# A change to a kernel

A Trainium2 kernel in raw Bass. Each change is traced through the code before it is run; then its result is given, and at the end why.

## The inputs

The reference program's inputs, by name, type and shape:

~~~text
x: float32 [4, 512, 1024]
ctx_4096: float32 [4, 64, 1024]
g_xattn: float32 [1]
g_ffn: float32 [1]
L0_xattn_Wq: float32 [1024, 4096]
L0_xattn_bq: float32 [4096]
L0_xattn_Wkv: float32 [1024, 2048]
L0_xattn_bkv: float32 [2048]
L0_xattn_Wo: float32 [4096, 1024]
L0_xattn_bo: float32 [1024]
L0_ffn_w12: float32 [2048, 1024]
L0_ffn_b12: float32 [2048]
L0_ffn_w3: float32 [1024, 1024]
L0_ffn_b3: float32 [1024]
~~~

## The kernel

This version passes the check below. Parts that the changes do not touch are left out, as marked.

~~~python
from contextlib import ExitStack
import numpy as np
import concourse.bass as bass
from concourse import mybir
F32 = mybir.dt.float32
F32R = mybir.dt.float32r
ALU = mybir.AluOpType
ACT = mybir.ActivationFunctionType
AX = mybir.AxisListType
P = 128
BATCH, SEQ, HID = 4, 512, 1024
KEYS = 64
HEADS, GROUPS, HDIM = 32, 8, 128
GH = HEADS // GROUPS
T = SEQ // P
SG = 4
SH = HEADS // SG
NK = SH * KEYS
KC = NK // P
MC = HID // P
# ... lines 21 to 23 left out
FF = 1024
FC = FF // P
PASSES = 2
HALF = 512
# ... lines 28 to 33 left out
WARM_UPS = 24
W_RING = 2
V_SLOTS = 5
M_SLOTS = 3
M0_SLOTS = 5
L2_ORDER = (0, 2, 1, 3)
L2_STEPS = (3, 4, 7, 8)
GENS = 3
GEN = 8
BLOCKS = GENS * GEN
HC = MC // 2
L_SLOTS = 12
R_SLOTS = 9
RES = 8
# ... lines 48 to 58 stand in the diff
         (6, 4, 6, 4), (6, 4, 6, 4), (8, 8, 0, 8), (0, 8, 0, 8))
def ln1(b):
    return 0 if b == 0 else 2 * b - 1
def ln2(b):
    return 2 * b + 2 if b < BATCH - 1 else 2 * BATCH - 1
def key_turns(sg):
    return [("M", sg, h, c) for h in range(SH) for c in range(MC // 2)]
def value_turns(sg):
    return [("V", sg, k, half, b) for k in range(KC) for half in range(2) for b in range(BATCH)]
def token_turns(which, b, t):
    return [(which, b, t, half) for half in range(2)]
def attend_turns(n):
    return [("A", n, half) for half in range(2)]
def with_bias(turns):
# ... lines 73 to 78 left out
def woven_parts():
# ... lines 80 to 82 left out
    for n, (m0, v0, m1, v1) in enumerate(WEAVE):
        for part, (m, v) in enumerate(((m0, v0), (m1, v1))):
# ... lines 85 to 90 left out
def token_step(n):
    b, at = divmod(n, SG * T)
    if at in L2_STEPS and 1 <= b < BATCH:
        return "L2", b - 1, L2_ORDER[L2_STEPS.index(at)]
    first = n - (SG * T - 2)
    b, t = divmod(first, SG * T)
    if first >= 0 and t < T and b + 1 < BATCH:
        return "L1", b + 1, t
    return None
def bank_turns():
# ... lines 101 to 114 left out
    for k in range(NS + 2):
        for i, turn in enumerate(WOVEN.get((k, 0), ())):
# ... lines 117 to 123 left out
        for i, turn in enumerate(WOVEN.get((k, 1), ())):
            put(turn, i % 5)
    for t in L2_ORDER:
        for turn in token_turns("L2", BATCH - 1, t):
# ... lines 128 to 130 left out
AT = {turn: n for n, turn in enumerate(TURNS)}
WOVEN_AT = {}
for _n in range(len(WEAVE)):
    for _part in range(2):
        for _turn in WOVEN[_n, _part]:
            if _turn[0] != "C":
                WOVEN_AT[_turn] = len(WOVEN_AT)
def by_act(turn):
    if turn in WOVEN_AT:
        return WOVEN_AT[turn] % 2 == 0
    return turn[0] in ("K", "M", "L1", "L2")
# ... lines 142 to 156 left out
def build(nc, x, ctx_t, g_xattn, g_ffn, wq_t, bq, wkv, bkv, wo, bo, w12, b12, w3, b3, ident_in, out):
    with ExitStack() as stack:
        sem = lambda name: stack.enter_context(nc.semaphore(name))
        bank = lambda name: stack.enter_context(nc.psum_tensor(name, [P, HALF], F32))
        KB = 1024
# ... lines 162 to 164 left out
        def at(name, shape, dt, offset):
            size = 4 * int(np.prod(shape[1:]))
            assert offset + size <= SIZE, name
            return nc.alloc_sbuf_tensor_at(name, shape, dt, offset=base + offset)
# ... lines 169 to 178 left out
        x2s = at("x2s", [P, 2, 2, HC, P], F32, 168 * KB)
# ... lines 180 to 188 left out
        wo_ring = at("wo_ring", [P, W_RING, 2, HALF], F32, 152 * KB)
        m_stage = [at(f"m_stage{s}", [P, BATCH - 1, MC // 2, KEYS], F32, (160, 163, 194)[s] * KB)
                   for s in range(M_SLOTS)]
        v_stage = [at(f"v_stage{s}", [P, HALF], F32, (166 + 2 * s) * KB) for s in range(V_SLOTS)]
# ... lines 193 to 199 left out
        ctx_lo = at("ctx_lo", [P, MC, CTX], F32R, 72 * KB)
        kv_out = at("kv_out", [P, KVJ, CTX], F32, 144 * KB)
        blank = at("blank", [P, P], F32, 160 * KB)
        l_at = [128 + 4 * s for s in range(4)] + [96 + 4 * s for s in range(4)] + [176 + 4 * s for s in range(4)]
        l_hi = [at(f"l_hi{s}", [P, HC, P], F32R, l_at[s] * KB) for s in range(L_SLOTS)]
        l_raw = [at(f"l_raw{s}", [P, HC, P], F32, (l_at[s] + 2) * KB) for s in range(L_SLOTS)]
        l_lo = [at(f"l_lo{s}", [P, HC, P], F32R, (l_at[s] + 2) * KB) for s in range(L_SLOTS)]
        r_at = (112, 0, 16, 64, 80, 32, 48, 160, 144)
        r_hi = [at(f"r_hi{s}", [P, HC, HALF], F32R, r_at[s] * KB) for s in range(R_SLOTS)]
        r_raw = [at(f"r_raw{s}", [P, HC, HALF], F32, (r_at[s] + 8) * KB) for s in range(R_SLOTS)]
        r_lo = [at(f"r_lo{s}", [P, HC, HALF], F32R, (r_at[s] + 8) * KB) for s in range(R_SLOTS)]
        w3_mix = at("w3_mix", [P, 6, HALF], F32, 48 * KB)
        resid = at("resid", [P, RES, HALF], F32, 64 * KB)
# ... lines 213 to 225 stand in the diff
        b12_sb = small("b12_sb", [P, 2 * FC])
        gates = small("gates", [P, 2])
        tanh_g = small("tanh_g", [P, 2])
        stats = small("stats", [P, T, 2, 6])
        mean_var = small("mean_var", [P, 2, T, 2])
        var_eps = small("var_eps", [P, 2, T])
        rstd = small("rstd", [P, 2, T])
        shift = small("shift", [P, 2, T])
        row_max = small("row_max", [P, 2, SH])
        row_sum = small("row_sum", [P, 2, SH])
        t1_sb = small("t1_sb", [P, HC, P])
        ps_w = [bank("ps_w0"), bank("ps_w1")]
        ps_o = [bank("ps_o0"), bank("ps_o1")]
# ... lines 239 to 242 left out
        block_banks = ((ps_s[0], ps_s[1], ps_t[1]), (ps_o[0], ps_o[1], ps_t[0]))
# ... lines 244 to 248 left out
        r_dram = nc.dram_tensor("r_scratch", (GENS, PRODUCTS, P, HC, HALF), F32, kind="Internal").ap()
        h_dram = nc.dram_tensor("h_scratch", (PASSES, 2, T, P, FC, P), F32, kind="Internal").ap()
# ... lines 251 to 287 left out
        right_in = [sem(f"right_in{j}") for j in range(PRODUCTS)]
        h_stored = [sem("h_stored0"), sem("h_stored1")]
# ... lines 290 to 295 left out
        product_done = sem("product_done")
# ... lines 297 to 302 left out
        norm_ready = sem("norm_ready")
# ... lines 304 to 309 left out
        copied = sem("copied")
# ... lines 311 to 330 left out
        sum_made = sem("sum_made")
        h_made = sem("h_made")
        out_made = sem("out_made")
# ... lines 334 to 336 left out
        b3_added = sem("b3_added")
# ... lines 338 to 345 left out
        def norm_turn(event, t):
            return event * T + (L2_ORDER.index(t) if event in second_norms else t)
        def wait_both(eng, turn):
            if by_dve(turn):
                eng.wait_ge(dve_turn, DVE_TURN[turn])
            if by_act(turn):
                eng.wait_ge(act_turn, ACT_TURN[turn])
        def wait_made(eng, turn):
            eng.wait_ge(w_ready, AT[turn] + 1)
        last_key = lambda sg: key_turns(sg)[-1]
        last_value = lambda sg: value_turns(sg)[-1]
        def wait_all(eng, turns):
            for counted, number, taker in ((act_turn, ACT_TURN, by_act), (dve_turn, DVE_TURN, by_dve)):
                taken = [number[turn] for turn in turns if taker(turn)]
                if taken:
                    eng.wait_ge(counted, max(taken))
        def m_store(sg, h, c2):
            return ((sg - 1) * SH + h) * 2 + c2 // 2
        def v_store(sg, k, half, b):
            return ((sg * KC + k) * 2 + half) * (BATCH - 1) + b - 1
        def wq_unit(sg, h):
            return (sg - 1) * SH + h
        def wo_unit(sg, k, half):
            return (sg * KC + k) * 2 + half
        def key_group(sg, h):
            return sg * SH // GH + h // GH
        def value_group(sg, k):
            return sg * SH // GH + 2 * k // GH
        def left_slot(blk, j):
            return (PRODUCTS * blk + L_PLACE[j]) % L_SLOTS
# ... lines 376 to 382 stand in the diff
            eng.wait_ge(b12_out, 16 * pairs)
            eng.wait_ge(b22_out, 32 * pairs)
            eng.wait_ge(t1_out, 16 * pairs)
# ... lines 386 to 391 stand in the diff
            for s in range(M_SLOTS):
                eng.wait_ge(m_stored[s], 16 * len(range(s, M_STORES, M_SLOTS)))
        def wait_v_stored(eng):
            for s in range(V_SLOTS):
                eng.wait_ge(v_stored[s], 16 * len(range(s, V_STORES, V_SLOTS)))
        def wait_m0_stored(eng):
            for s in range(M0_SLOTS):
                eng.wait_ge(m0_stored[s], 16 * len(range(s, SH, M0_SLOTS)))
        def free_m0_stage(eng, h):
            if h >= M0_SLOTS:
                eng.wait_ge(m0_stored[h % M0_SLOTS], 16 * (h // M0_SLOTS))
        def free_m_stage(eng, n):
            if n >= M_SLOTS:
                eng.wait_ge(m_stored[n % M_SLOTS], 16 * (n // M_SLOTS))
            elif n == M_SLOTS - 1:
                eng.wait_ge(bias_added, T)
        def free_v_stage(eng, n):
            if n >= V_SLOTS:
                eng.wait_ge(v_stored[n % V_SLOTS], 16 * (n // V_SLOTS))
        @block.sync
        def _(sp):
            part = MC // CTX_PARTS
            ctx_k = ctx_t.rearrange("p (k c n) -> k p c n", k=CTX_PARTS, c=part)
            for k in range(CTX_PARTS):
                sp.dma_start(ctx_raw[:, k * part:(k + 1) * part, :], ctx_k[k]).then_inc(ctx_in[k], 16)
                if k < 2:
                    cols = slice(k * HALF, (k + 1) * HALF)
# ... lines 419 to 423 left out
            sp.dma_start(b12_sb[:, :], b12).then_inc(consts_in, 16)
# ... lines 425 to 437 left out
            def load_wq(unit):
                sg, h = divmod(unit, SH)
                if unit >= W_RING:
                    before, m = divmod(unit - W_RING, SH)
                    wait_made(sp, ("M", before + 1, m, MC // 2 - 1))
                sp.dma_start(wq_ring[:, unit % W_RING, :], wq_v[sg + 1, h]).then_inc(wq_in[unit % W_RING], 16)
            def load_wo(unit):
                pair, half = divmod(unit, 2)
                sg, k = divmod(pair, KC)
                if unit >= W_RING:
                    before, m = divmod(unit - W_RING, 2 * KC)
                    wait_made(sp, ("V", before, m // 2, m % 2, BATCH - 1))
                cols = slice(half * HALF, (half + 1) * HALF)
# ... lines 451 to 500 left out
            for n in range(len(WEAVE)):
                for part in range(2):
                    for turn in WOVEN[n, part]:
                        if turn[0] == "C":
                            spread_bias(turn[1])
                        elif turn[0] == "M":
                            _, sg, h, c2 = turn
# ... lines 508 to 512 left out
                        else:
                            _, sg, k, half, b = turn
# ... lines 515 to 539 left out
            def load_left(blk):
                if blk >= 1:
                    sp.wait_ge(left_hi_ready, PRODUCTS * blk)
                for n, j in enumerate(RAW_LEFT):
                    row, half = divmod(n, 2)
                    free_left(sp, blk, j)
                    if blk < 2 * GEN:
                        of = w12[blk % GEN + row * FC].rearrange("p (s c n) -> s p c n", s=2, n=P)[half]
                    else:
                        p, u, k = (blk - 2 * GEN) // 4, (blk - 2 * GEN) // 2 % 2, blk % 2
                        sp.wait_ge(h_stored[u], 16 * GEN * (p + 1))
                        of = h_dram[p, u, 2 * k + row, :, half * HC:(half + 1) * HC, :]
                    sp.dma_start(l_raw[left_slot(blk, j)][:, :, :], of).then_inc(left_in[n], 16)
            def load_right(n):
# ... lines 554 to 560 stand in the diff
                    of = r_dram[gen, j]
                sp.dma_start(r_raw[n % R_SLOTS][:, :, :], of).then_inc(right_in[j], 16)
            def load_w3_mix(c):
                if c >= 1:
                    sp.wait_ge(w3_mix_out, 32 * c)
                sp.dma_start(w3_mix[:, 0:4, :].rearrange("p (s u) n -> p s (u n)", s=2), w3_rows[c])\
                    .then_inc(w3_mix_in, 16)
            def load_resid(blk):
                for r in range(4):
                    b, t, half = out_tile(blk, r)
                    n, times = resid_number(blk, r), blk - 2 * GEN
                    if times >= 1:
                        sp.wait_ge(resid_in[r], 16 * times)
                    if times >= 2:
                        sp.wait_ge(out_stored[r], 16 * (times - 1))
                    sp.dma_start(resid[:, n % RES, :], x1_tiles[b, t, :, half * HALF:(half + 1) * HALF])\
# ... lines 577 to 584 left out
            sp.wait_ge(s_ready, NS)
            for n in range(1, 5):
                load_right(n)
            wait_made(sp, ("A", NS - 1, 1))
            sp.wait_ge(s_free, NS)
            load_right(5)
            load_left(1)
            load_right(6)
            for blk in range(1, BLOCKS):
                if blk + 1 < BLOCKS:
                    load_left(blk + 1)
                if blk == 5:
                    wait_x2_mixed(sp, 2 * BATCH)
                    load_right(7)
# ... lines 599 to 609 stand in the diff
                if blk % GEN == GEN - 1 and blk + 1 < BLOCKS:
# ... lines 611 to 617 stand in the diff
        def _(pool):
            nc.gpsimd.memset(blank[:, :], 0.0).then_inc(blank_ready, 1)
            for j in range(KVJ):
                u, g = divmod(j, GROUPS)
                pool.wait_ge(act_turn, ACT_TURN[("K", j)])
                pool.dma_start(kv_dram[u, g], kv_out[:, j, :]).then_inc(kv_stored[u][g], 16)
            pool.wait_ge(tanh_ready, 1)
            def scale_bo(n):
                pool.wait_ge(bo_in, 16 * n)
                nc.gpsimd.tensor_scalar(bo_row[:, :], bo_row[:, :], tanh_g[:, 0:1], None, ALU.mult)\
                    .then_inc(rows_ready, 1)
                pool.wait_ge(rows_ready, n)
            def add_bo(b, t):
                pool.wait_ge(norm_ready, norm_turn(ln1(b), t) + 1)
                nc.gpsimd.tensor_tensor(acc[b % 2][:, t, :], acc[b % 2][:, t, :], bo_row[:, :], ALU.add)\
                    .then_inc(bias_added, 1)
            def add_b3_and_store(b, t):
                pool.wait_ge(norm_ready, norm_turn(ln2(b), t) + 1)
                nc.gpsimd.tensor_tensor(acc[b % 2][:, t, :], acc[b % 2][:, t, :], b3_row[:, :], ALU.add)\
                    .then_inc(b3_added, 1)
                pool.wait_ge(b3_added, b * T + L2_ORDER.index(t) + 1)
                pool.dma_start(x1_tiles[b, t], acc[b % 2][:, t, :]).then_inc(x1_stored[t], 16)
            def mix_x2(b, k):
# ... lines 641 to 643 left out
                pool.wait_ge(act_turn, ACT_TURN[("L2", b, k + 2, 1)])
# ... lines 645 to 686 left out
            for n in range(len(WEAVE)):
                for part in range(2):
                    for turn in WOVEN[n, part]:
                        if turn[0] == "M" and turn[3] % 2 == 1:
                            _, sg, h, c2 = turn
# ... lines 692 to 697 left out
                        if turn[0] == "V" and turn[4] >= 1:
                            _, sg, k, half, b = turn
                            s = v_store(sg, k, half, b) % V_SLOTS
                            wait_both(pool, turn)
                            pool.dma_start(v_dram[b - 1, sg, k, :, half * HALF:(half + 1) * HALF], v_stage[s][:, :])\
# ... lines 703 to 707 left out
            nc.gpsimd.tensor_scalar(b3_row[:, :], b3_row[:, :], tanh_g[:, 1:2], None, ALU.mult)\
# ... lines 709 to 718 left out
            for c in range(HC):
                mix_w3(c)
        @block.tensor
        def _(pe):
            def three_pass(ps, w_hi_ap, w_lo_ap, m_hi_ap, m_lo_ap, first, final, resumed=False):
                pe.matmul(ps, w_hi_ap, m_hi_ap, start=first, stop=False, skip_group_check=resumed)
# ... lines 725 to 750 left out
            def key_product(turn):
                _, sg, h, c2 = turn
# ... lines 753 to 765 left out
            def value_product(turn):
                _, sg, k, half, b = turn
# ... lines 768 to 783 left out
            def transpose_tokens(which, b, t):
                q = norm_turn(ln1(b) if which == "L1" else ln2(b), t)
                pe.wait_ge(norm_ready, q + 1)
                for turn in token_turns(which, b, t):
                    half = turn[3]
                    free_bank(turn)
                    for c in range(4):
                        mm = pe.transpose(on(turn)[:, c * P:(c + 1) * P],
                                          x_norm[:, q % 2, (4 * half + c) * P:(4 * half + c + 1) * P], ident[:, :])
                    mm.then_inc(w_ready, 1)
# ... lines 794 to 818 left out
            def attend(n):
# ... lines 820 to 822 left out
                for turn in attend_turns(n):
                    half = turn[2]
                    cols = slice(half * HALF, (half + 1) * HALF)
# ... lines 826 to 842 left out
            for n in range(NS + 2):
                if n < NS:
                    scores(n)
                for turn in WOVEN.get((n, 0), ()):
                    product(turn)
                if 1 <= n <= NS:
                    transpose_probs(n - 1)
                if token_step(n):
                    transpose_tokens(*token_step(n))
                if n >= 2:
                    attend(n - 2)
                for turn in WOVEN.get((n, 1), ()):
                    product(turn)
# ... lines 856 to 863 stand in the diff
                if j == 0 and blk == 0:
                    pe.wait_ge(s_free, NS)
                    wait_both(pe, last_on_t1)
                if j == 0 and blk == 1:
# ... lines 868 to 890 stand in the diff
            act.dma_start(gates[:, 1:2], g_ffn).then_inc(gates_in, 16)
            def split_wkv_hi(j):
                act.wait_ge(wkv_in[j % KV_RING], 16 * (j // KV_RING + (j % KV_RING > 0)))
                if j >= KV_RING:
                    wait_made(act, ("K", j - KV_RING))
                nc.scalar.activation(wkv_hi[:, j % KV_RING, :], wkv_raw[:, j % KV_RING, :], ACT.Copy)\
                    .then_inc(wkv_hi_ready, 1)
            def take_key_value(j):
                wait_made(act, ("K", j))
                nc.scalar.activation(kv_out[:, j, :], on(("K", j))[:, 0:CTX], ACT.Identity, bias=bkv_sb[:, j:j + 1])\
                    .then_inc(act_turn, 1)
            def root(event):
                act.wait_ge(var_ready, event + 1)
                nc.scalar.activation(rstd[:, event % 2, :], var_eps[:, event % 2, :], ACT.Sqrt).then_inc(std_ready, 1)
            def normalise(event, b, t):
# ... lines 906 to 910 left out
                if q >= 2:
                    before, s = divmod(q - 2, T)
                    which = [(("L1", v) if ln1(v) == before else ("L2", v)) for v in range(BATCH)
                             if before in (ln1(v), ln2(v))][0]
                    wait_made(act, (which[0], which[1], s if which[0] == "L1" else L2_ORDER[s], 1))
                nc.scalar.activation(x_norm[:, q % 2, :], acc[b % 2][:, t, :], ACT.Identity,
                                     bias=shift[:, event % 2, t:t + 1], scale=rstd[:, event % 2, t:t + 1])\
                    .then_inc(norm_ready, 1)
            def tokens_hi(which, b, t):
                for turn in token_turns(which, b, t):
                    half = turn[3]
                    wait_made(act, turn)
                    if which == "L2" and t < 2 and half == 0 and 2 * b + t >= 1:
                        wait_x2_mixed(act, 2 * b + t)
                    if which == "L1":
                        to = x_hi[:, t, 4 * half:4 * half + 4, :]
                    else:
                        to = x2s[:, t // 2, half]
                    nc.scalar.activation(to, on(turn)[:, :].rearrange("p (c n) -> p c n", c=4), ACT.Copy)\
                        .then_inc(act_turn, 1)
            def first_key_product_out(turn):
                _, _, h, c2 = turn
                ps = on(turn)[:, :].rearrange("p (c b m) -> p c b m", c=2, b=BATCH)
                wait_made(act, turn)
                if c2 % 2 == 0:
                    free_m0_stage(act, h)
                    nc.scalar.activation(m0_stage[h % M0_SLOTS][:, :, 2 * c2:2 * c2 + 2, :].rearrange("p b c m -> p c b m"),
                                         ps[:, :, 1:BATCH, :], ACT.Copy)
                nc.scalar.activation(m_hi[:, 2 * c2:2 * c2 + 2, h * KEYS:(h + 1) * KEYS], ps[:, :, 0, :], ACT.Copy)\
                    .then_inc(act_turn, 1)
            def key_product_out(turn):
                _, sg, h, c2 = turn
# ... lines 943 to 947 left out
                nc.scalar.activation(m_raw[:, h, 2 * c2:2 * c2 + 2, :], ps[:, :, 0, :], ACT.Copy)
                free_m_stage(act, n)
                nc.scalar.activation(m_stage[n % M_SLOTS][:, :, c:c + 2, :].rearrange("p b c m -> p c b m"),
                                     ps[:, :, 1:BATCH, :], ACT.Copy).then_inc(act_turn, 1)
            def value_product_out(turn):
                _, sg, k, half, b = turn
                wait_made(act, turn)
                if b == 0:
                    act.wait_ge(v_ready, sg * 4)
                    to = v_raw[:, k, half * HALF:(half + 1) * HALF]
                else:
                    n = v_store(sg, k, half, b)
                    free_v_stage(act, n)
                    to = v_stage[n % V_SLOTS][:, :]
                nc.scalar.activation(to, on(turn)[:, :], ACT.Copy).then_inc(act_turn, 1)
# ... lines 963 to 968 left out
            def split_m_hi(i, piece):
# ... lines 970 to 978 left out
                nc.scalar.activation(m_hi[:, c, :].rearrange("p c (h m) -> p c h m", h=SH),
                                     m_raw[:, :, c, :].rearrange("p h c m -> p c h m"), ACT.Copy)\
                    .then_inc(m_hi_ready, 1)
            def split_v_hi(i, half, piece):
# ... lines 983 to 990 left out
                ks, cols = slice(2 * piece, 2 * piece + 2), slice(half * HALF, (half + 1) * HALF)
                nc.scalar.activation(v_hi[:, ks, cols], v_raw[:, ks, cols], ACT.Copy).then_inc(v_hi_ready, 1)
# ... lines 993 to 995 left out
            def probs_hi(n):
                act.wait_ge(t_ready, n + 1)
                nc.scalar.activation(pt_hi[:, n % 2, :, :].rearrange("p c n -> p (c n)"), ps_t[0][:, :], ACT.Copy)\
                    .then_inc(pt_hi_ready, 1)
            def split_left_hi(blk, j):
                s = left_slot(blk, j)
                if j in (0, 1, 6):
                    act.wait_ge(left_in[RAW_LEFT.index(j)], 16 * (blk + 1))
                else:
                    act.wait_ge(left_mixed, 4 * blk + {2: 1, 5: 2, 3: 3, 4: 4}[j])
                nc.scalar.activation(l_hi[s][:, :, :], l_raw[s][:, :, :], ACT.Copy).then_inc(left_hi_ready, 1)
            def split_right_hi(n):
                s = n % R_SLOTS
                act.wait_ge(right_in[n % PRODUCTS], 16 * (n // PRODUCTS + 1))
                for piece in range(2):
                    cs = slice(2 * piece, 2 * piece + 2)
                    nc.scalar.activation(r_hi[s][:, cs, :], r_raw[s][:, cs, :], ACT.Copy).then_inc(right_hi_ready, 1)
            def split_right_hi_at(blk, place):
                if (blk, place) in R_SPLIT:
                    split_right_hi(R_SPLIT[blk, place])
            for k in range(CTX_PARTS):
                part = slice(k * (MC // CTX_PARTS), (k + 1) * (MC // CTX_PARTS))
                act.wait_ge(ctx_in[k], 16)
                nc.scalar.activation(ctx_hi[:, part, :], ctx_raw[:, part, :], ACT.Copy).then_inc(ctx_hi_ready, 1)
                if k < 2:
                    cols = slice(k * HALF, (k + 1) * HALF)
                    act.wait_ge(wkv0_in[k], 16)
                    nc.scalar.activation(wkv_hi[:, 0, cols], wkv_raw[:, 0, cols], ACT.Copy).then_inc(wkv0_hi_ready, 1)
# ... lines 1024 to 1037 left out
            for turn in key_turns(0):
                first_key_product_out(turn)
                if turn[2] % 2 == 1 and turn[3] == MC // 2 - 1:
                    t = turn[2] // 2
                    tokens_hi("L1", 0, t)
                    if t + 2 < T:
                        normalise(0, 0, t + 2)
            for n in range(NS + 2):
# ... lines 1046 to 1062 left out
                if token_step(n):
                    tokens_hi(*token_step(n))
# ... lines 1065 to 1069 left out
                if soon:
                    normalise(ln1(soon[1]) if soon[0] == "L1" else ln2(soon[1]), soon[1], soon[2])
                if n == NS - 3:
                    for j in range(4):
                        split_left_hi(0, j)
                if n == NS - 2:
                    for j in range(4, PRODUCTS):
                        split_left_hi(0, j)
                if n == NS - 1:
                    split_right_hi(0)
                if n == NS:
                    split_right_hi(1)
                    split_right_hi(2)
                if n == NS + 1:
# ... lines 1084 to 1115 stand in the diff
                act.wait_ge(out_made, n + 1)
                if blk > 2 * GEN:
                    act.wait_ge(out_stored[r], 16 * (blk - 2 * GEN))
                act.dma_start(out_tiles[b, t, :, half * HALF:(half + 1) * HALF], resid[:, n % RES, :])\
                    .then_inc(out_stored[r], 16)
# ... lines 1121 to 1166 stand in the diff
            store_out(BLOCKS - 1, 2)
            store_out(BLOCKS - 1, 3)
            for r in range(4):
                act.wait_ge(out_stored[r], 16 * GEN)
        @block.vector
        def _(dve):
            def split_wkv_lo(j):
                dve.wait_ge(wkv_hi_ready, j)
                s = j % KV_RING
                nc.vector.tensor_tensor(wkv_lo[:, s, :], wkv_raw[:, s, :], wkv_hi[:, s, :].bitcast(F32), ALU.subtract)\
                    .then_inc(wkv_ready, 1)
            def token_stats(b, t):
                for half in range(2):
                    done = nc.vector.bn_stats(stats[:, t, half, :], acc[b % 2][:, t, half * HALF:(half + 1) * HALF])
                return done
            def first_stats(b, t):
                dve.wait_ge(x_in[t], 16 * (b + 1))
                done = token_stats(b, t)
                if t == T - 1:
                    done.then_inc(stats_ready, 1)
            def variances(event):
# ... lines 1188 to 1190 left out
                for t in range(T):
                    done = nc.vector.bn_aggr(mean_var[:, event % 2, t, :],
                                             stats[:, t, :, :].rearrange("p a b -> p (a b)"))
                done.then_inc(stats_ready, 1)
                dve.wait_ge(stats_ready, 2 * event + 2)
                nc.vector.tensor_scalar(var_eps[:, event % 2, :], mean_var[:, event % 2, :, 1], EPS, None, ALU.add)\
                    .then_inc(var_ready, 1)
            def inverse_roots(event):
# ... lines 1199 to 1203 left out
                nc.vector.tensor_tensor(w, r, r, ALU.mult).then_inc(ln_step, 1)
                dve.wait_ge(ln_step, event * LN_STEPS + 2)
                nc.vector.scalar_tensor_tensor(out=w, in0=w, scalar=-0.5, in1=v, op0=ALU.mult, op1=ALU.mult)\
                    .then_inc(ln_step, 1)
                dve.wait_ge(ln_step, event * LN_STEPS + 3)
                nc.vector.scalar_tensor_tensor(out=r, in0=w, scalar=1.5, in1=r, op0=ALU.add, op1=ALU.mult)\
                    .then_inc(ln_step, 1)
                dve.wait_ge(ln_step, event * LN_STEPS + 4)
                nc.vector.scalar_tensor_tensor(out=w, in0=mean_var[:, s, :, 0], scalar=-1.0, in1=r,
                                               op0=ALU.mult, op1=ALU.mult).then_inc(ln_step, 1)
# ... lines 1214 to 1226 left out
            def first_key_product_out(turn):
                _, _, h, c2 = turn
# ... lines 1229 to 1238 left out
            def key_product_out(turn):
                _, sg, h, c2 = turn
# ... lines 1241 to 1249 left out
            def value_product_out(turn):
                _, sg, k, half, b = turn
                wait_made(dve, turn)
                if b == 0:
                    dve.wait_ge(v_ready, sg * 4)
                    to = v_raw[:, k, half * HALF:(half + 1) * HALF]
                else:
                    n = v_store(sg, k, half, b)
                    free_v_stage(dve, n)
                    to = v_stage[n % V_SLOTS][:, :]
                nc.vector.tensor_copy(to, on(turn)[:, :]).then_inc(dve_turn, 1)
# ... lines 1261 to 1275 left out
            def split_v_lo(i, half, piece):
                dve.wait_ge(v_hi_ready, i * 4 + 2 * half + piece + 1)
                ks, cols = slice(2 * piece, 2 * piece + 2), slice(half * HALF, (half + 1) * HALF)
# ... lines 1279 to 1282 left out
            def softmax_start(n):
# ... lines 1284 to 1289 left out
                nc.vector.tensor_tensor(probs[:, n % 3, :], ps_s[n % 2][:, :], sbias[:, i % 2, :], ALU.add)\
# ... lines 1291 to 1296 left out
            def softmax_end(n):
                dve.wait_ge(exped, n + 1)
                nc.vector.tensor_reduce(row_sum[:, n % 2, :], tile(n), AX.X, ALU.add).then_inc(summed, 1)
# ... lines 1300 to 1302 left out
                nc.vector.tensor_tensor(tile(n), tile(n), spread(row_sum[:, n % 2, :]), ALU.mult)\
# ... lines 1304 to 1311 left out
            def accumulate(n, half):
                b, t = n // (SG * T), n % T
                cols = slice(half * HALF, (half + 1) * HALF)
# ... lines 1315 to 1319 left out
                nc.vector.scalar_tensor_tensor(out=acc[b % 2][:, t, cols], in0=on(("A", n, half))[:, :],
                                               scalar=tanh_g[:, 0:1], in1=acc[b % 2][:, t, cols],
                                               op0=ALU.mult, op1=ALU.add).then_inc(dve_turn, 1)
            def second_stats(b, t):
                dve.wait_ge(dve_turn, DVE_TURN[("A", (b + 1) * SG * T - T + t, 1)])
                done = token_stats(b, t)
                if t == T - 1:
                    done.then_inc(stats_ready, 1)
            def mix_left(blk):
# ... lines 1329 to 1337 left out
                nc.vector.tensor_tensor(s1, a21, a22, ALU.add).then_inc(left_mixed, 1)
# ... lines 1339 to 1343 left out
            def split_left_lo(blk, j):
                s = left_slot(blk, j)
                dve.wait_ge(left_hi_ready, PRODUCTS * blk + j + 1)
                nc.vector.tensor_tensor(l_lo[s][:, :, :], l_raw[s][:, :, :], l_hi[s][:, :, :].bitcast(F32),
                                        ALU.subtract).then_inc(left_ready, 1)
# ... lines 1349 to 1355 left out
            def split_right_lo_at(blk, place):
                if (blk, place) in R_SPLIT:
                    split_right_lo(R_SPLIT[blk, place])
            for k in range(CTX_PARTS):
# ... lines 1360 to 1363 left out
                if k < 2:
                    cols = slice(k * HALF, (k + 1) * HALF)
# ... lines 1366 to 1384 left out
            for n in range(NS + 2):
# ... lines 1386 to 1429 left out
                if n == NS - 3:
                    for j in range(4):
                        split_left_lo(0, j)
                if n == NS - 2:
                    for j in range(4, PRODUCTS):
                        split_left_lo(0, j)
                if n == NS - 1:
                    split_right_lo(0)
                if n == NS:
                    split_right_lo(1)
                    split_right_lo(2)
                if n == NS + 1:
                    split_right_lo(3)
# ... lines 1443 to 1480 stand in the diff
                    split_left_lo(blk + 1, 1)
                split_right_lo_at(blk, "mixed")
                block_sum(blk, 1)
                if not hidden:
# ... lines 1485 to 1508 stand in the diff
    a = {k: np.asarray(v) for k, v in inputs.items()}
    every = lambda v: np.ascontiguousarray(np.broadcast_to(v.reshape(1, -1), (P, v.size)))
    cols = lambda v: np.ascontiguousarray(v.reshape(-1, P).T)
    def units(w):
        k, n = w.shape
        return np.ascontiguousarray(w.reshape(k // P, P, n // P, P).transpose(2, 1, 0, 3)).reshape(n // P, P, k)
    ctx = a["ctx_4096"].reshape(BATCH * KEYS, HID)
    arrays = {
        "x": np.ascontiguousarray(a["x"].reshape(BATCH * SEQ, HID)),
        "ctx_t": np.ascontiguousarray(ctx.T.reshape(MC, P, -1).transpose(1, 0, 2)).reshape(P, -1),
        "g_xattn": every(a["g_xattn"]),
        "g_ffn": every(a["g_ffn"]),
        "wq_t": np.ascontiguousarray(a["L0_xattn_Wq"].T),
# ... lines 1522 to 1533 left out
    aps = {n: nc.dram_tensor(n, v.shape, mybir.dt.from_np(v.dtype), kind="ExternalInput").ap()
           for n, v in arrays.items()}
# ... lines 1536 to 1539 left out
~~~

## The check

Each version is built for the chip and then run in the instruction-level simulator with its race detector on. The run must end, and the outputs must be finite and agree with the reference within bounds. A version can fail by a data race, a semaphore race, a deadlock, NaN or inf, wrong values, a read of memory that it has not written, or a refusal by the build. The simulator fills memory that was never written with NaN and refuses most reads of bytes that still belong to an earlier tile.

## Change 1, to the kernel above

~~~diff
--- before.py
+++ after.py
@@ -48,11 +48,18 @@
 PRODUCTS = 7
 L_PLACE = (0, 1, 4, 5, 6, 2, 3)
 RAW_LEFT = (0, 1, 5, 6)
-R_SPLIT = {(0, "start"): 4, (0, "first"): 5, (0, "mixed"): 6}
+ORDER = [(0, 0)]
+for _blk in range(BLOCKS):
+    ORDER += [(_blk, _j) for _j in range(1, PRODUCTS - 1)]
+    ORDER += [(_blk + 1, 0)] if _blk + 1 < BLOCKS else []
+    ORDER += [(_blk, PRODUCTS - 1)]
+DONE = {_product: _n + 1 for _n, _product in enumerate(ORDER)}
+R_SPLIT = {(0, "start"): 4, (0, "first"): 5, (0, "late"): 6}
 for _g in range(1, GENS):
     R_SPLIT.update({(GEN * _g - 2, "second"): 7 * _g, (GEN * _g - 2, "third"): 7 * _g + 1,
-                    (GEN * _g - 1, "second"): 7 * _g + 2, (GEN * _g - 1, "third"): 7 * _g + 3,
-                    (GEN * _g, "start"): 7 * _g + 4, (GEN * _g, "first"): 7 * _g + 5, (GEN * _g, "mixed"): 7 * _g + 6})
+                    (GEN * _g - 1, "mixed"): 7 * _g + 2, (GEN * _g - 1, "second"): 7 * _g + 3,
+                    (GEN * _g - 1, "third"): 7 * _g + 4, (GEN * _g, "start"): 7 * _g + 5,
+                    (GEN * _g, "first"): 7 * _g + 6})
 LATE_TOKENS = {(1, 0): 0, (1, 2): 2, (3, 0): 1, (3, 2): 3}
 WEAVE = ((0, 8, 0, 8), (0, 8, 0, 8), (10, 4, 10, 4), (12, 4, 0, 4),
          (5, 4, 5, 4), (5, 4, 5, 4), (4, 4, 4, 4), (4, 4, 0, 4),
@@ -213,13 +220,14 @@
         c12_sb = at("c12_sb", [P, HALF], F32, 192 * KB)
         c22_sb = at("c22_sb", [P, HALF], F32, 194 * KB)
         c11_sb = at("c11_sb", [P, HALF], F32, 196 * KB)
+        h1_late = at("h1_late", [P, HALF], F32, 198 * KB)
         top = [202 * KB]
         def small(name, shape):
             start = top[0]
             top[0] += -(-4 * int(np.prod(shape[1:])) // 32) * 32
             return at(name, shape, F32, start)
         ident = small("ident", [P, P])
-        c21_sb = at("c21_sb", [P, HALF], F32, top[0])
+        h0_sb = at("h0_sb", [P, HALF], F32, top[0])
         sb_out = small("sb_out", [P, 2, CTX])
         bq_sb = small("bq_sb", [P, GROUPS, GH])
         bkv_sb = small("bkv_sb", [P, KVJ])
@@ -376,7 +384,7 @@
         def free_left(eng, blk, j):
             n = PRODUCTS * blk + L_PLACE[j] - L_SLOTS
             if n >= 0:
-                eng.wait_ge(product_done, PRODUCTS * (n // PRODUCTS) + L_PLACE.index(n % PRODUCTS) + 1)
+                eng.wait_ge(product_done, DONE[n // PRODUCTS, L_PLACE.index(n % PRODUCTS)])
         def wait_x2_mixed(eng, pairs):
             eng.wait_ge(b11_out, 32 * pairs)
             eng.wait_ge(b21_out, 16 * pairs)
@@ -386,6 +394,8 @@
         def out_tile(blk, r):
             p, u, k = (blk - 2 * GEN) // 4, (blk - 2 * GEN) // 2 % 2, blk % 2
             return 2 * p + k, 2 * u + (0, 0, 1, 1)[r], (0, 1, 1, 0)[r]
+        def h1_sb(blk):
+            return c12_sb if blk < 4 else h1_late
         def resid_number(blk, r):
             return 4 * (blk - 2 * GEN) + r
         def wait_m_stored(eng):
@@ -554,7 +564,7 @@
                 gen, j = divmod(n, PRODUCTS)
                 before = n - R_SLOTS
                 if before >= 0:
-                    sp.wait_ge(product_done, PRODUCTS * (GEN * (before // PRODUCTS) + GEN - 1) + before % PRODUCTS + 1)
+                    sp.wait_ge(product_done, DONE[GEN * (before // PRODUCTS) + GEN - 1, before % PRODUCTS])
                 if gen == 2 and j in (0, 1, 4):
                     of = w3_blocks[{0: 0, 1: 1, 4: 1}[j], {0: 0, 1: 0, 4: 1}[j]]
                 else:
@@ -599,11 +609,11 @@
                     for t in range(T):
                         sp.wait_ge(x1_stored[t], 16 * BATCH)
                     load_right(8)
-                if GEN <= blk < GEN + HC:
-                    if blk == GEN:
-                        sp.wait_ge(product_done, PRODUCTS * GEN)
-                    load_w3_mix(blk - GEN)
-                if blk == 2 * GEN - 3:
+                if GEN < blk <= GEN + HC:
+                    if blk == GEN + 1:
+                        sp.wait_ge(product_done, DONE[GEN - 1, PRODUCTS - 1])
+                    load_w3_mix(blk - GEN - 1)
+                if blk == 2 * GEN - 2:
                     sp.wait_ge(w3_mix_out, 32 * HC)
                     load_right(14)
                     load_right(15)
@@ -611,7 +621,7 @@
                     for j in range(2, PRODUCTS):
                         load_right(PRODUCTS * ((blk + 1) // GEN) + j)
                 if blk == 2 * GEN - 1:
-                    sp.wait_ge(product_done, PRODUCTS * blk + 6)
+                    sp.wait_ge(product_done, DONE[blk, 5])
                 if 2 * GEN - 1 <= blk < BLOCKS - 1:
                     load_resid(blk + 1)
         @block.gpsimd
@@ -856,8 +866,8 @@
             def block_product(blk, j):
                 gen = blk // GEN
                 u, v, w = block_banks[blk % 2]
-                bank_of = (u, w, v, u, v, u, w)[j]
-                starts = j in (0, 1, 2, 6)
+                bank_of = (u, w, v, u, v, u, u)[j]
+                starts = j in (0, 1, 2)
                 pe.wait_ge(left_ready, PRODUCTS * blk + j + 1)
                 if blk % GEN == 0:
                     pe.wait_ge(right_ready, 2 * (PRODUCTS * gen + j) + 2)
@@ -868,23 +878,24 @@
                     pe.wait_ge(t_free, NS)
                     wait_both(pe, ("A", NS - 1, 0))
                     wait_both(pe, ("A", NS - 1, 1))
-                if j == 0 and blk >= 2:
-                    pe.wait_ge(sum_made, 4 * (blk - 1))
+                if j == 0 and 2 <= blk < 2 * GEN + 2:
+                    pe.wait_ge(h_made, 2 * (blk - 1))
+                if j == 0 and blk >= 2 * GEN + 2:
+                    pe.wait_ge(out_made, 4 * (blk - 1 - 2 * GEN))
                 if j in (3, 4, 5):
-                    pe.wait_ge(copied, 4 * blk + j - 2)
+                    pe.wait_ge(copied, 3 * blk + j - 2)
                 if j == 6:
-                    pe.wait_ge(sum_made, 4 * blk + 1)
+                    pe.wait_ge(sum_made, 3 * blk + 3)
                 s, r = left_slot(blk, j), (PRODUCTS * gen + j) % R_SLOTS
                 for c in range(HC):
                     mm = three_pass(bank_of[:, :], l_hi[s][:, c, :], l_lo[s][:, c, :], r_hi[r][:, c, :],
                                     r_lo[r][:, c, :], starts and c == 0, c == HC - 1, not starts)
                 mm.then_inc(product_done, 1)
             last_on_t1 = [turn for turn in TURNS if BANK[turn] == 2][-1]
-            for blk in range(BLOCKS):
-                for j in range(PRODUCTS):
-                    block_product(blk, j)
-                    if (blk, j) in LATE_TOKENS:
-                        transpose_tokens("L2", BATCH - 1, LATE_TOKENS[blk, j])
+            for blk, j in ORDER:
+                block_product(blk, j)
+                if (blk, j) in LATE_TOKENS:
+                    transpose_tokens("L2", BATCH - 1, LATE_TOKENS[blk, j])
         @block.scalar
         def _(act):
             act.dma_start(gates[:, 0:1], g_xattn).then_inc(gates_in, 16)
@@ -1084,32 +1095,27 @@
                     split_right_hi(3)
             def copy_product(blk, k):
                 u, v, _ = block_banks[blk % 2]
-                to = (c11_sb, c22_sb, c12_sb, c21_sb)[k]
-                act.wait_ge(product_done, PRODUCTS * blk + (1, 3, 4, 6)[k])
+                act.wait_ge(product_done, DONE[blk, (0, 2, 3)[k]])
                 if blk == 0 and k == 0:
                     act.wait_ge(bias_added, BATCH * T)
                 if 1 <= blk <= 2 * GEN:
                     act.wait_ge(h_made, 2 * blk)
-                    if k >= 2:
-                        act.wait_ge(h_stored[3 - k], 16 * blk)
+                    if k == 2 and blk <= 4:
+                        act.wait_ge(h_stored[1], 16 * blk)
                 if blk > 2 * GEN:
-                    act.wait_ge(out_made, 4 * (blk - 1 - 2 * GEN) + (1, 3, 2, 4)[k])
-                if k == 3 and blk < 2 * GEN:
-                    f = FC + blk % GEN
-                    nc.scalar.activation(to[:, :], u[:, :], ACT.Identity, bias=b12_sb[:, f:f + 1]).then_inc(copied, 1)
-                else:
-                    nc.scalar.activation(to[:, :], (v if k == 1 else u)[:, :], ACT.Copy).then_inc(copied, 1)
+                    act.wait_ge(out_made, 4 * (blk - 1 - 2 * GEN) + (1, 3, 2)[k])
+                nc.scalar.activation((c11_sb, c22_sb, c12_sb)[k][:, :], (u, v, u)[k][:, :], ACT.Copy)\
+                    .then_inc(copied, 1)
             def silu(blk, k):
                 f = blk % GEN
-                act.wait_ge(sum_made, 4 * blk + k + 1)
+                act.wait_ge(sum_made, 3 * blk + k + 1)
                 to = (c11_sb, c12_sb)[k]
                 nc.scalar.activation(to[:, :], to[:, :], ACT.Silu, bias=b12_sb[:, f:f + 1]).then_inc(silu_ready, 1)
-            def store_hidden(blk):
+            def store_hidden(blk, u):
                 p, f = divmod(blk, GEN)
-                for k, u in enumerate((1, 0)):
-                    act.wait_ge(h_made, 2 * blk + k + 1)
-                    act.dma_start(h_dram[p, u, :, :, f, :].rearrange("t p n -> p t n"),
-                                  (c21_sb, c12_sb)[u][:, :].rearrange("p (t n) -> p t n", t=T)).then_inc(h_stored[u], 16)
+                act.wait_ge(h_made, 2 * blk + 2 - u)
+                act.dma_start(h_dram[p, u, :, :, f, :].rearrange("t p n -> p t n"),
+                              (h0_sb, h1_sb(blk))[u][:, :].rearrange("p (t n) -> p t n", t=T)).then_inc(h_stored[u], 16)
             def store_out(blk, r):
                 b, t, half = out_tile(blk, r)
                 n = resid_number(blk, r)
@@ -1121,46 +1127,54 @@
             last = ln2(BATCH - 1)
             for blk in range(BLOCKS):
                 more = blk + 1 < BLOCKS
+                split_right_hi_at(blk, "start")
                 if blk == 0:
                     root(last)
-                split_right_hi_at(blk, "start")
                 if blk == 2:
                     normalise(last, BATCH - 1, 1)
                     normalise(last, BATCH - 1, 3)
-                for at_product, t in [(j, t) for (late, j), t in LATE_TOKENS.items() if late == blk][:1]:
-                    tokens_hi("L2", BATCH - 1, t)
                 if 1 <= blk <= 2 * GEN:
-                    store_hidden(blk - 1)
+                    store_hidden(blk - 1, 1)
                 if blk > 2 * GEN:
                     store_out(blk - 1, 2)
+                late = [t for (at_block, _), t in LATE_TOKENS.items() if at_block == blk]
+                if late:
+                    tokens_hi("L2", BATCH - 1, late[0])
+                copy_product(blk, 0)
+                if 1 <= blk <= 2 * GEN:
+                    store_hidden(blk - 1, 0)
+                if blk > 2 * GEN:
                     store_out(blk - 1, 3)
-                copy_product(blk, 0)
                 if blk < 2 * GEN:
                     silu(blk, 0)
                 copy_product(blk, 1)
                 split_right_hi_at(blk, "first")
-                if more:
+                if late:
+                    tokens_hi("L2", BATCH - 1, late[1])
+                if more and blk > 0:
                     split_left_hi(blk + 1, 0)
                     split_left_hi(blk + 1, 1)
-                for at_product, t in [(j, t) for (late, j), t in LATE_TOKENS.items() if late == blk][1:]:
-                    tokens_hi("L2", BATCH - 1, t)
                 copy_product(blk, 2)
+                split_right_hi_at(blk, "late")
+                if more and blk == 0:
+                    split_left_hi(blk + 1, 0)
+                    split_left_hi(blk + 1, 1)
                 if blk == 0:
                     normalise(last, BATCH - 1, 0)
                     normalise(last, BATCH - 1, 2)
+                split_right_hi_at(blk, "mixed")
                 if more:
                     split_left_hi(blk + 1, 2)
                     split_left_hi(blk + 1, 3)
-                    split_left_hi(blk + 1, 4)
-                split_right_hi_at(blk, "mixed")
                 if blk < 2 * GEN:
                     silu(blk, 1)
-                copy_product(blk, 3)
                 split_right_hi_at(blk, "second")
                 if more:
+                    split_left_hi(blk + 1, 4)
                     split_left_hi(blk + 1, 5)
+                split_right_hi_at(blk, "third")
+                if more:
                     split_left_hi(blk + 1, 6)
-                split_right_hi_at(blk, "third")
                 if blk >= 2 * GEN:
                     store_out(blk, 0)
                     store_out(blk, 1)
@@ -1443,38 +1457,59 @@
             def block_sum(blk, r):
                 u, v, w = block_banks[blk % 2]
                 f = FC + blk % GEN
-                to = (c11_sb, c12_sb, c22_sb, c21_sb)[r]
-                dve.wait_ge(copied, 4 * blk + (1, 3, 4, 4)[r])
-                dve.wait_ge(product_done, PRODUCTS * blk + (2, 5, 6, 7)[r])
+                to = (c11_sb, c12_sb, c22_sb)[r]
+                dve.wait_ge(copied, 3 * blk + (1, 3, 2)[r])
+                dve.wait_ge(product_done, DONE[blk, (1, 4, 5)[r]])
                 if r == 2 and blk < 2 * GEN:
                     done = nc.vector.scalar_tensor_tensor(out=to[:, :], in0=u[:, :], scalar=b12_sb[:, f:f + 1],
                                                           in1=to[:, :], op0=ALU.add, op1=ALU.add)
                 else:
-                    done = nc.vector.tensor_tensor(to[:, :], (w, v, u, w)[r][:, :], to[:, :], ALU.add)
+                    done = nc.vector.tensor_tensor(to[:, :], (w, v, u)[r][:, :], to[:, :], ALU.add)
                 done.then_inc(sum_made, 1)
             def hidden_units(blk, k):
-                lin, gate = ((c22_sb, c12_sb), (c21_sb, c11_sb))[k]
-                to = (c12_sb, c21_sb)[k]
-                dve.wait_ge(sum_made, 4 * blk + 3 + k)
                 dve.wait_ge(silu_ready, 2 * blk + 2 - k)
-                nc.vector.tensor_tensor(to[:, :], lin[:, :], gate[:, :], ALU.mult).then_inc(h_made, 1)
+                if k == 0:
+                    dve.wait_ge(sum_made, 3 * blk + 3)
+                    if blk == 4:
+                        dve.wait_ge(b3_added, BATCH * T)
+                    if blk >= 5:
+                        dve.wait_ge(h_stored[1], 16 * blk)
+                    nc.vector.tensor_tensor(h1_sb(blk)[:, :], c22_sb[:, :], c12_sb[:, :], ALU.mult).then_inc(h_made, 1)
+                else:
+                    f = FC + blk % GEN
+                    dve.wait_ge(product_done, DONE[blk, 6])
+                    if blk >= 1:
+                        dve.wait_ge(h_stored[0], 16 * blk)
+                    nc.vector.scalar_tensor_tensor(out=h0_sb[:, :], in0=block_banks[blk % 2][0][:, :],
+                                                   scalar=b12_sb[:, f:f + 1], in1=c11_sb[:, :],
+                                                   op0=ALU.add, op1=ALU.mult).then_inc(h_made, 1)
             def output(blk, r):
                 n = resid_number(blk, r)
-                dve.wait_ge(sum_made, 4 * blk + r + 1)
+                if r < 3:
+                    dve.wait_ge(sum_made, 3 * blk + r + 1)
+                    total = (c11_sb, c12_sb, c22_sb)[r]
+                else:
+                    dve.wait_ge(product_done, DONE[blk, 6])
+                    total = block_banks[blk % 2][0]
                 dve.wait_ge(resid_in[r], 16 * (blk - 2 * GEN + 1))
-                nc.vector.scalar_tensor_tensor(out=resid[:, n % RES, :], in0=(c11_sb, c12_sb, c22_sb, c21_sb)[r][:, :],
+                nc.vector.scalar_tensor_tensor(out=resid[:, n % RES, :], in0=total[:, :],
                                                scalar=tanh_g[:, 1:2], in1=resid[:, n % RES, :],
                                                op0=ALU.mult, op1=ALU.add).then_inc(out_made, 1)
             for blk in range(BLOCKS):
                 more = blk + 1 < BLOCKS
                 hidden = blk < 2 * GEN
                 split_right_lo_at(blk, "start")
+                if 1 <= blk <= 2 * GEN:
+                    hidden_units(blk - 1, 1)
+                if blk > 2 * GEN:
+                    output(blk - 1, 3)
                 block_sum(blk, 0)
                 if not hidden:
                     output(blk, 0)
                 if blk == 0:
                     inverse_roots(ln2(BATCH - 1))
                 split_right_lo_at(blk, "first")
+                split_right_lo_at(blk, "late")
                 if more:
                     mix_left(blk + 1)
                     split_left_lo(blk + 1, 0)
@@ -1485,24 +1520,20 @@
                     output(blk, 1)
                 if more:
                     split_left_lo(blk + 1, 2)
-                    split_left_lo(blk + 1, 3)
                 split_right_lo_at(blk, "second")
                 block_sum(blk, 2)
-                if more:
-                    split_left_lo(blk + 1, 4)
                 if hidden:
                     hidden_units(blk, 0)
                 else:
                     output(blk, 2)
+                if more:
+                    split_left_lo(blk + 1, 3)
+                    split_left_lo(blk + 1, 4)
+                    split_left_lo(blk + 1, 5)
                 split_right_lo_at(blk, "third")
-                block_sum(blk, 3)
-                if hidden:
-                    hidden_units(blk, 1)
-                else:
-                    output(blk, 3)
                 if more:
-                    split_left_lo(blk + 1, 5)
                     split_left_lo(blk + 1, 6)
+            output(BLOCKS - 1, 3)
 def kernel(**inputs):
     import concourse.bacc as bacc
     from concourse.bass_utils import run_bass_kernel_spmd
~~~

### Trace

1. Hunks in order.
- Constants: `ORDER` and `DONE` are added; `R_SPLIT` is rearranged.
- Buffers: `h1_late` at 198 KB is new; `h0_sb` replaces `c21_sb` at the same `top[0]`.
- `free_left`, `load_right`, the `w3_mix` and `resid` waits use `DONE`; `load_w3_mix` moves to blocks 9..12 and rights 14, 15 to sp block 14.
- PE: product 6 goes to bank `u` and accumulates; its waits use `h_made`, `out_made`, `copied` (3 per block) and `sum_made` (3 per block); the order is `ORDER`.
- ACT: three copies, two separate hidden stores, tokens and splits moved.
- DVE: three sums; `hidden_units(blk, 1)` and `output(blk, 3)` read PSUM and move to the next block's start.

2. `DONE` by hand: ORDER is (0,0)..(0,5),(1,0),(0,6),(1,1)..(1,5),(2,0),(1,6). So DONE[0,0]=1, [0,5]=6, [1,0]=7, [0,6]=8, [1,1]=9, [1,5]=13, [2,0]=14, [1,6]=15. In the middle [7,0]=49, [6,6]=50, [7,5]=55, [8,0]=56, [7,6]=57. The last is [23,6]=168. The Trainium skill's tensor-engine page states that matmuls start and complete in program order, so each number names its product. `BLOCKS` and `PRODUCTS` stand above the loop that uses them.

3. Is the sum still right? Bank `u` takes j=0, 3, 5, 6; `c11_sb` takes u after 0, `c12_sb` after 3, and `block_sum(blk, 2)` reads u after 5. The old fourth tile was u after 5, plus the b12 bias, plus product 6. Now product 6 adds to u itself (`starts` is false), and the bias enters through `scalar=b12_sb[:, f:f + 1]` in `hidden_units`, or not at all in the output blocks, as before. Between (blk,5) and (blk,6) comes (blk+1,0), which starts only in the other parity's banks, so no bit of u is cleared. The values agree.

4. Bank ordering within a block. j=3 waits `copied` 3blk+1 (u copied), j=4 waits 3blk+2 (v copied), j=5 waits 3blk+3 (u copied again). j=6 waits `sum_made` 3blk+3, which is the third sum, the last earlier reader of u. DVE then reads u after `DONE[blk, 6]`. No engine meets PE in a bank.

5. Bank reuse two blocks later. (2,0) waits `h_made` 2, which is `hidden_units(0, 1)`, the last reader of u; `hidden_units(0, 0)` before it waited `sum_made` 3, so w and v are read too. (17,0) waits `h_made` 32 (block 15). (18,0) waits `out_made` 4, which is `output(16, 3)`, issued at DVE block 17's start; the outputs before it waited their sums. (1,0) keeps its waits for the attention banks. Closed.

6. SBUF tiles over blocks. `copy_product(1, 0)` waits `h_made` 2, after the last reader of c11. c22 is read by `hidden_units(blk - 1, 0)`, also covered. c12 is both h1 tile and copy target for blocks 0..3; copies 1..4 with k=2 wait `h_stored[1]` 16·blk. From block 5 the DMA reads `h1_late`, whose writer waits the same count. `h0_sb`'s writer waits `h_stored[0]` 16·blk. In the output blocks copies wait `out_made` base +1, +3, +2, matching the readers `output` 0, 2, 1.

7. First writes of the moved tiles. `h0_sb` lies on `sb_out`, as `c21_sb` did. Its first writer is now DVE, after `silu_ready` 1, which follows ACT's copy that waited `bias_added` 16. Does any `sb_out` reader finish later? Its lines are left out; the printed ones show none. `h1_late` is first written in block 4 after `b3_added` 16, which fits `b3_row` lying there; the declaration is left out. The c11 copy's wait on `bias_added` 16 also covers the other row. Can the b3 wait close a cycle? `normalise` of tokens 1 and 3 is in ACT block 2, and the token transposes are in PE blocks 1 and 3, all before DVE block 4 is needed.

8. Left slots. For load_left(2): j=0 waits DONE[0,5]=6, j=1 waits DONE[0,6]=8, j=5 [0,2], j=6 [0,3]. For block 8: j=0 [6,5], j=1 [6,6]=50. Could (blk-1,6) wait on that load? It waits only its own left data and `sum_made` of block blk-1. Mixed j=3, 4 of blk+1 wait (blk,0) and (blk,1). ACT still splits j=0..6 in order, so `left_hi_ready` numbers hold; DVE likewise.

9. Right slots. Right 9 (slot 0) waits [7,0]=49, 10 [7,1], 13 [7,4]; sp issues these in block 7. ACT and DVE split right 9 at (7,"mixed"), 10 "second", 11 "third", 12 and 13 in block 8: same order on both engines. The latest needed product for right 9 is long done when ACT has passed copy 2 of block 7. Rights 14, 15 are loaded at sp block 14, after `w3_mix_out` 128, and split in ACT block 14. w3_mix occupies 48..60 KB, which is right slot 6; its first load waits DONE[7,6]=57 and right 15 waits the mixes. Rights 16..20 wait [15,0]..[15,4]. `resid` at 64..80 KB lies on slot 3, whose last right is n=12, gen 1 j=5; sp waits DONE[15,5]. Closed.

10. Startup cycle test. PE runs (0,5), then (1,0) (needs `left_ready` 8), then token 0's transpose (needs `norm_ready` 29), then (0,6). ACT in block 0: right 4, root, copy 0, silu, copy 1, right 5, copy 2, right 6, left (1,0),(1,1), then `normalise`. None waits on (0,6). DVE: sum 0, roots, rights 5 and 6, mix, left lo, sums 1 and 2. Right 6's lo waits on ACT past copy 2, which needs only (0,3). So (1,0) gets its data and the transpose its row.

11. Later blocks. ACT block 1 waits `h_made` 1, then tokens after (1,0), then copy 0, which needs `h_made` 2, hence (0,6); (0,6) needs `sum_made` 3, already made in DVE block 0. The second token is taken after copy 1 (product 2), where PE has run its transpose. At blocks 2/3, tokens 1 and 3 are normalised early in ACT block 2, before (3,0). For blocks above 0, left (blk+1,0),(blk+1,1) splits precede copy 2; their loads need at most (blk-1,6). DVE's deferred `hidden_units(blk-1, 1)` waits (blk-1,6), which PE reaches after (blk,0), whose left data were split in block blk-1. No cycle.

12. Counts and operands. `store_hidden(blk, 1)` waits `h_made` 2blk+1, u=0 waits 2blk+2: matching k=0, then k=1. Each h store finishes before the next of the same u starts, so `h_stored` cannot be met by a mixture. Tail: `output(23, 3)` follows the loop, and `store_out(23, 3)` waits `out_made` 32, of 32 made. The new DVE operations have one PSUM input, legal by the Trainium skill's PSUM page.

13. No fault is found. The riskiest new access is DVE's read of u after the deferred product 6, closed by `dve.wait_ge(product_done, DONE[blk, 6])` together with PE's `h_made` wait before reuse. What remains open is the unseen layout around 198 KB and unseen users of changed counts. The forecast is a pass.

Verdict before the run: it passes the check (chance of passing: 86 in 100).

### Result

The version passed the check. It also gave the right result on a Trainium2 chip.

## Why change 1 passed

A near version failed with a data race:

~~~text
RaceCondition: Single-core race (core 0)
WRITE(h1_late_161) without proper synchronization with prior op READ(b3_row_66) which is Pool instruction #301, but this WRITE is only synchronized with Pool instructions through #297.
Prior Instruction I-1545 :  PL TensorTensor wait:S[norm_ready]>=32 out=[dt.float32@acc1_58_set+3072:[[4096, 128], [1, 1024]]] in=[dt.float32@acc1_58_set+3072:[[4096, 128], [1, 1024]], dt.float32@b3_row_66_set:[[1024, 128], [1, 1024]]] op=AluOpType.add  update:S[b3_added]++1
[cut]
~~~

From that version to this one:

~~~diff
--- before.py
+++ after.py
@@ -1471,4 +1471,6 @@
                 if k == 0:
                     dve.wait_ge(sum_made, 3 * blk + 3)
+                    if blk == 4:
+                        dve.wait_ge(b3_added, BATCH * T)
                     if blk >= 5:
                         dve.wait_ge(h_stored[1], 16 * blk)
~~~

The weakest place is the second h1 tile. Blocks 0 to 3 write h1 into `c12_sb`; from block 4 `h1_sb` returns `h1_late`. The near version's message places `h1_late` over `b3_row`, which Pool still reads in `add_b3_and_store`.

The pair is named. The read is Pool's add with `norm_ready`>=32. That is batch 3, token 3: event 7 gives 28, its place in `L2_ORDER` adds 3, and the wait adds 1. The same add raises `b3_added` to 3*4+3+1 = 16. The write to `h1_late` was ordered only through Pool #297, while the read is #301.

`norm_ready` releases Pool, but tells Vector nothing about when Pool has finished. The versions differ only in `if blk == 4: dve.wait_ge(b3_added, BATCH * T)`. Its target is 16, so it covers all sixteen adds before the first write there. Later `h1_late` writes follow on the same engine.

The wait closes no cycle: tokens 1 and 3 are normalised at the start of Scalar's block 2, and Pool's adds need no block-4 result.

The rule comes from the message and the code: a write over a tile that another engine still reads needs a wait reached only after that engine's last read.

The PSUM side also holds: (2,0) waits `h_made` 2, after the last read of `u`. The near version was not run on the chip.

The trace in hindsight. Step 7 decided it: it found the write of `h1_late` in block 4 after `b3_added` 16 and showed that the wait closes no cycle. One sentence is too strong: step 8 says that (blk-1,6) waits "only" its own left data and `sum_made`, but in blocks 0, 8 and 16 `block_product` also waits `right_ready`. Those rights are loaded before the left load in question, so the conclusion stands. Recounted, DONE[0,6]=8, DONE[7,6]=57 and DONE[23,6]=168 hold, as do `out_made` 32, the left waits 6 and 8, and the w3_mix loads in blocks 9 to 12.

Step 7 rested on a left-out declaration for `b3_row` lying at 198 KB; the near version's message settles that overlap. Its other unprinted points, the readers of `sb_out` and "the other row", are settled by the pass only as far as the checker's detector sees. Step 13 ranked the deferred read of `u` as riskiest, while the near version broke at `h1_late`.

To carry over. When a change lays a new tile over bytes that another engine still reads, find that engine's last read and check that the first write waits for a count reached only after it. A semaphore that merely releases the reader does not order the write.
